# A change to a kernel

A Trainium2 kernel in raw Bass. Each change is traced through the code before it is run; then its result is given, and at the end why.

## The inputs

The reference program's inputs, by name, type and shape:

~~~text
L0_attn_x: float32 [8, 1024, 256]
L0_attn_w_qkv: float32 [768, 256]
L0_attn_w_proj: float32 [256, 256]
L0_attn_b_proj: float32 [256]
L0_ffn_gate_w: float32 [16, 256]
L0_ffn_gate_b: float32 [16]
L0_ffn_We1: float32 [16, 256, 128]
L0_ffn_be1: float32 [16, 128]
L0_ffn_We2: float32 [16, 128, 256]
L0_ffn_be2: float32 [16, 256]
L0_ffn_We3: float32 [16, 256, 128]
L0_ffn_be3: float32 [16, 128]
L0_ffn_ws1: float32 [256, 256]
L0_ffn_bs1: float32 [256]
L0_ffn_ws2: float32 [256, 256]
L0_ffn_bs2: float32 [256]
L0_ffn_ws3: float32 [256, 256]
L0_ffn_bs3: float32 [256]
~~~

## The kernel

This version passes the check below. Parts that the changes do not touch are left out, as marked.

~~~python
from contextlib import ExitStack
import numpy as np
import concourse.bass as bass
from concourse import mybir
FP32, BF16 = mybir.dt.float32, mybir.dt.bfloat16
I32, U32 = mybir.dt.int32, mybir.dt.uint32
ALU, ACT, AX = mybir.AluOpType, mybir.ActivationFunctionType, mybir.AxisListType
P = 128
BATCHES, SEQ, C = 8, 1024, 256
TOKENS = BATCHES * SEQ
NT = SEQ // P
KC = C // P
E, GROUPS, INTER = 16, 4, 128
# ... lines 14 to 22 left out
TILES = 2 * TOKENS // P + E - 1
SPARE = E * REGION
SPARE_TILES = TILES - 2 * TOKENS // P
# ... lines 26 to 38 left out
PAIRS = NT // 2
class Names:
    pass
def wait(eng, sem, count):
    if count > 0:
        eng.wait_ge(sem, count)
# ... lines 45 to 57 left out
def allocate(nc, ctx):
# ... lines 59 to 61 left out
    m.xres = sb("xres", [P, BATCHES, NT, C])
# ... lines 63 to 65 left out
    m.tile_b13 = sb("tile_b13", [P, 2, TILES])
# ... lines 67 to 80 left out
    m.before = sb("before", [P, P], BF16)
    m.rev = sb("rev", [P, E])
    m.earlier = sb("earlier", [P, GROUPS, GROUPS])
# ... lines 84 to 91 left out
    m.work = sb("work", [P, 4 * HALF])
# ... lines 93 to 95 left out
    m.rstd = sb("rstd", [P, NT])
# ... lines 97 to 127 left out
    m.slots = sb("slots", [P, XS, 2, NT], U32)
# ... lines 129 to 142 left out
    m.rev_of = sb("rev_of", [P, TILES])
    m.is_expert = sb("is_expert", [P, TILES])
    m.rf = sb("rf", [P, SLOTS, 2])
    m.half_bs2 = sb("half_bs2", [P, C])
# ... lines 147 to 159 left out
    m.bank = [ctx.enter_context(nc.psum_tensor(f"bank{i}", [P, 512], FP32)) for i in range(8)]
    m.xs = [part.rearrange("p (i r) -> p i r", i=NT)
            for part in (m.rows[:, 0:NT * ROW], m.rows[:, NT * ROW:2 * NT * ROW], m.att[:, 0:NT * ROW])]
# ... lines 163 to 166 left out
    def part(at, n, width):
        return m.rows[:, at:at + n * width].rearrange("p (n w) -> p n w", n=n)
    m.rin = part(0, SLOTS, ROW)
    m.rT = part(SLOTS * ROW, RB, C)
    m.rgT = part(SLOTS * ROW + RB * C, RB, P)
    m.rw13 = m.att[:, 0:RB * KC * C].rearrange("p (n w) -> p n w", n=RB)
    m.rsilu = m.att[:, RB * KC * C:RB * (KC * C + P)].rearrange("p (n w) -> p n w", n=RB)
    m.ry = m.xn
    m.table = m.att[0:1, NT * ROW:NT * ROW + 2 * TQ].bitcast(I32)
    m.gT = m.work[:, :].rearrange("p (g m n) -> p g m n", g=2, m=2)
    m.silu = sb("silu", [P, 2, HALF])
    m.kq = m.work[:, :].rearrange("p (i n) -> p i n", i=NT)
    m.ylq = m.rows[:, 0:YSLOTS * 4 * C].rearrange("p (s k n) -> p s k n", s=YSLOTS, k=2)
    m.m_sb = m.rows[:, YSLOTS * 4 * C:YSLOTS * 4 * C + KC * C].rearrange("p (c n) -> p c n", c=KC)
# ... lines 181 to 187 stand in the diff
def part_of(n):
    if n == 0:
        return 0, "up", 0
    b, k = divmod(n - 1, 6)
# ... lines 192 to 199 stand in the diff
    s = Names()
    s.passed = sem("waits_passed")
    s.pool_steps, s.dve_steps = sem("pool_steps"), sem("dve_steps")
    s.bias_loaded, s.bias_split, s.bias_bounced = sem("bias_loaded"), sem("bias_split"), sem("bias_bounced")
    s.rows_zeroed, s.bias_placed = sem("rows_zeroed"), sem("bias_placed")
    s.x_in = [sem(f"x_in{b}") for b in range(BATCHES)]
    s.weights_in, s.experts_in, s.att_weights_in = sem("ffn_weights_in"), sem("experts_in"), sem("att_weights_in")
    s.spare_out, s.setup_done = sem("spare_out"), sem("setup_done")
    s.stats_ready, s.rstd_ready, s.nmr_ready = sem("stats_ready"), sem("rstd_ready"), sem("nmr_ready")
    s.xn_half, s.xT_ready, s.xT_copied = sem("xn_half"), sem("xT_ready"), sem("xT_copied")
    s.logits_ready, s.shift_ready, s.exp_ready = sem("logits_ready"), sem("shift_ready"), sem("exp_ready")
    s.sel_ready, s.rank_ready, s.rank_read = sem("sel_ready"), sem("rank_ready"), sem("rank_read")
# ... lines 212 to 231 left out
    s.q_ready, s.q_copied, s.q_scaled = sem("q_ready"), sem("q_copied"), sem("q_scaled")
    s.qT_ready, s.qT_copied = sem("qT_ready"), sem("qT_copied")
    s.ay_ready, s.ay_added = sem("ay_ready"), sem("ay_added")
    s.routed_in = [sem(f"routed_in{n}") for n in range(YSLOTS)]
    s.f_loaded = [sem(f"f_loaded{n}") for n in range(FSLOTS)]
    s.f_added, s.f_stored = sem("f_added"), sem("f_stored")
    ffn_loads = ((m.gate_w[:], d.gate_w), (m.gate_b[:], d.gate_b), (m.ws1[:], d.ws1), (m.ws3[:], d.ws3),
                 (m.ws2[:], d.ws2), (m.bs1[:], d.bs1), (m.bs3[:], d.bs3))
    expert_loads = ((m.w13[:], d.w13), (m.w2[:], d.w2), (m.b13[0:E, :], d.be13))
    att_loads = ((m.w_qkv, d.w_qkv), (m.w_proj, d.w_proj))
    nb = NBIAS // P
    bias_f, bias_r = m.xn[:, 0, 0:nb], m.xn[:, 1, 0:nb]
# ... lines 244 to 250 stand in the diff
    gram_ps = (g_ps, ctx_ps)
    def x_tiles(b, i, n):
        return m.xres[:, b, i:i + n, :].rearrange("p i c -> p (i c)")
    def piece(n):
        b, h = divmod(n, PIECES)
        return x_tiles(b, h * NT // PIECES, NT // PIECES)
    def routed(t):
        return 0 <= t < TILES
    with nc.Block() as block:
        @block.sync
        def _(sp):
            xv = d.x.rearrange("b (p j) c -> b p (j c)", p=P)
            def load_x(b):
                sp.dma_start(m.xres[:, b, :, :].rearrange("p j c -> p (j c)"), xv[b]).then_inc(s.x_in[b], 16)
            def pads(L):
                sp.wait_ge(s.pads_ready, L + 1)
                _, starts = nc.values_load_multi_w_load_instructions(
                    m.pad_to[0:1, :], engines=(sp.engine,), min_val=0, max_val=SPARE - P,
                    skip_runtime_bounds_check_because="a region holds a row for every token and a tile more")
                for start in starts:
                    sp.dma_start(d.xg[bass.ds(start, P), :], m.pad[:]).then_inc(s.padded, 16)
            def load_rows(L):
# ... lines 273 to 276 left out
                for i in range(TILES):
                    t = L * TILES + i
                    wait(sp, s.rT_ready, t + 1 - SLOTS)
                    wait(sp, s.rmeta_ready, t + 1 - SLOTS)
# ... lines 281 to 287 left out
            sp.dma_start(m.half_bs2[:], d.biases[BS2:BS2 + C].rearrange("(o c) -> o c", o=1).to_broadcast([P, C])
# ... lines 289 to 311 left out
            for n in range(BATCHES * PAIRS):
                b, h = divmod(n, PAIRS)
                wait(sp, s.combined, n - YSLOTS + 1)
                sp.dma_start(m.ylq[:, n % YSLOTS], yv[b][:, :, 2 * h * C:2 * (h + 1) * C]
                             ).then_inc(s.routed_in[n % YSLOTS], 16)
            pads(1)
            load_rows(1)
            all_routed(1)
            for n in range(BATCHES * PIECES):
                b, h = divmod(n, PIECES)
                wait(sp, s.f_added, 2 * (n - FSLOTS + 1))
                sp.dma_start(m.yf[n % FSLOTS], yv[b][:, :, h * PIECE:(h + 1) * PIECE]).then_inc(s.f_loaded[n % FSLOTS], 16)
        @block.tensor
        def _(pe):
            def transpose(r, n):
# ... lines 327 to 334 stand in the diff
                last.then_inc(s.xT_ready, 1)
            def gate(r, i):
                xnT = m.xnTs[r % BATCHES % XS]
                if i == 0:
                    pe.wait_ge(s.xT_copied, 4 * r + 4)
                    wait(pe, s.shift_ready, r)
                for c in range(KC):
                    last = nc.tensor.matmul(logits_ps[:, i * E:(i + 1) * E], xnT[:, c, i * P:(i + 1) * P],
                                            m.gate_w[:, c, :], start=c == 0, stop=c == KC - 1)
                if i == NT - 1:
                    last.then_inc(s.logits_ready, 1)
            def gate_tiles(r, tiles):
                for i in tiles:
                    gate(r, i)
            def up(r, u, between):
                g, mi = divmod(u, 2)
                xnT = m.xnTs[r % BATCHES % XS]
                pe.wait_ge(s.xT_copied, 4 * r + 2 * g + 2)
                wait(pe, s.gated_ready, 4 * r + u - 1)
                if r == BATCHES and u == 0:
                    pe.wait_ge(s.ay_added, PAIRS * BATCHES)
                    pe.wait_ge(s.qT_copied, PAIRS * BATCHES)
                if r % BATCHES == BATCHES - 1 and u == 3:
                    pe.wait_ge(s.rgated_ready, TILES * (r // BATCHES + 1))
                    pe.wait_ge(s.ry_scaled, TILES * (r // BATCHES + 1))
# ... lines 360 to 367 left out
            def down(r, g, between):
# ... lines 369 to 371 left out
                if r % BATCHES == BATCHES - 1 and g == 0:
                    pe.wait_ge(s.ry_scaled, TILES * (r // BATCHES + 1))
                for j in range(2):
                    wait(pe, s.y_added, PAIRS * r + 2 * g + j - 1)
# ... lines 376 to 378 left out
                                                    m.gT[:, g, mi, t * P:(t + 1) * P], m.ws2[:, mi, :],
                                                    start=mi == 0, stop=mi == KC - 1)
                        if t % 2:
                            last.then_inc(s.y_ready, 1)
                        between(t)
            def shared(L, n, between=lambda j: None):
                b, kind, k = part_of(n)
                if b == BATCHES:
                    return
                if kind == "up":
                    up(L * BATCHES + b, k, between)
                else:
# ... lines 391 to 398 stand in the diff
                                            m.sel[:, i:i + 1, :].to_broadcast([P, NT - i, E]),
                                            start=False, stop=i == NT - 1)
                last.then_inc(s.rank_ready, 1)
# ... lines 402 to 407 stand in the diff
                last.then_inc(s.rows_ready, 1)
            def tile_biases(L):
                if L == 0:
                    pe.wait_ge(s.experts_in, 16 * len(expert_loads))
                pe.wait_ge(s.is_expert_ready, L + 1)
                for n in range(2):
                    last = nc.tensor.matmul(logits_ps[:, n * TILES:(n + 1) * TILES],
                                            m.b13[0:E, n * INTER:(n + 1) * INTER], m.is_expert[0:E, :],
                                            start=True, stop=True)
                last.then_inc(s.tile_b13_ready, 1)
            def route(L):
# ... lines 419 to 452 stand in the diff
                        tables(L)
                    if n == TAIL[4]:
                        tile_biases(L)
            def expert_at(i):
                _, (loaded,) = nc.values_load_multi_w_load_instructions(
                    m.table[0:1, i:i + 1], engines=(pe.engine,), min_val=0, max_val=(E - 1) * C,
                    skip_runtime_bounds_check_because="the table's making bounds them")
                return loaded
            def experts(L):
                pe.wait_ge(s.tile_b13_copied, L + 1)
                if L == 0:
# ... lines 464 to 466 left out
                for i in range(-2, TILES + 2):
                    t = L * TILES + i
                    if routed(i + 2):
                        a = t + 2
                        pe.wait_ge(s.rows_in[a % SLOTS], 16 * (a // SLOTS) + 16)
                        wait(pe, s.rT_copied, a - 1)
# ... lines 473 to 476 left out
                    if routed(i):
                        pe.wait_ge(s.rw13_copied, t + 1)
                        pe.wait_ge(s.rT_copied, t + 1)
                        wait(pe, s.rgated_ready, t + 1 - RB)
# ... lines 481 to 487 left out
                    if routed(i - 2):
# ... lines 489 to 491 left out
                        wait(pe, s.ry_scaled, y + 1 - RB)
# ... lines 493 to 497 left out
            def a_transpose(b, n):
                g, c = divmod(n, KC)
                pe.wait_ge(s.a_xn_half, 2 * b + g + 1)
                wait(pe, s.a_xT_copied, 4 * b + n - 1)
                if b == 0 and n == 0:
                    pe.wait_ge(s.rT_copied, TILES)
# ... lines 504 to 507 left out
            def keys(b, i):
                pe.wait_ge(s.a_xT_copied, 4 * b + (2 if i < PAIRS else 4))
                wait(pe, s.k_copied, NT * b + i - 1)
# ... lines 511 to 516 left out
            def gram(b, i):
                pe.wait_ge(s.k_copied, NT * b + i + 1)
                if i == 0:
                    wait(pe, s.ay_added, PAIRS * b)
# ... lines 521 to 527 left out
            def queries(b, p):
                if p < 2:
                    wait(pe, s.qT_copied, PAIRS * (b - 1) + p + 3)
# ... lines 531 to 590 left out
            for n in HELD:
                shared(0, n)
# ... lines 593 to 597 left out
            for b in range(BATCHES):
                more = b + 1 < BATCHES
# ... lines 600 to 610 left out
                for p in range(PAIRS):
# ... lines 612 to 614 left out
                    if more:
                        a_transpose(b + 1, p)
                    elif p < 2:
                        transpose(BATCHES, 2 * p)
                        transpose(BATCHES, 2 * p + 1)
                    else:
                        gate_tiles(BATCHES, range(4 * p - 8, 4 * p - 4))
                if more:
# ... lines 623 to 627 left out
            for n in HELD:
                shared(1, n)
        @block.scalar
        def _(act):
            def normalise(r):
                b = r % BATCHES
                act.wait_ge(s.nmr_ready, r + 1)
                if b >= XS or r >= BATCHES:
                    act.wait_ge(s.scattered[b % XS], rows_sent(r // BATCHES, b - XS))
                if r == BATCHES:
                    act.wait_ge(s.combined, BATCHES * PAIRS)
                if r == BATCHES + 1:
                    act.wait_ge(s.ay_ready, BATCHES * PAIRS)
                for i in range(NT):
                    last = nc.scalar.activation(m.xs[b % XS][:, i, 0:C], m.xres[:, b, i, :], ACT.Identity,
                                                bias=m.nmr[:, i:i + 1], scale=m.rstd[:, i:i + 1])
                    if i % PAIRS == PAIRS - 1:
                        last.then_inc(s.xn_half, 1)
            def copy_xT(r, n):
# ... lines 647 to 650 left out
                elif r == 0:
                    act.wait_ge(s.bias_bounced, 16)
                elif r == BATCHES:
                    act.wait_ge(s.g_ready, BATCHES)
                elif r > BATCHES:
                    act.wait_ge(s.ay_ready, BATCHES * PAIRS)
                nc.scalar.copy(m.xnTs[r % BATCHES % XS][:, c, g * HALF:(g + 1) * HALF], xT_ps[:]).then_inc(s.xT_copied, 1)
            def shared(L, n):
                b, kind, u = part_of(n)
                if b == BATCHES or kind == "down":
                    return
                mi = u % 2
                act.wait_ge(s.h1_ready, 4 * (L * BATCHES + b) + u + 1)
                nc.scalar.activation(m.silu[:, mi, :], h1_ps[mi][:], ACT.Silu,
                                     bias=m.bs1[:, mi:mi + 1]).then_inc(s.silu_ready, 1)
            def exponentials(r):
                act.wait_ge(s.shift_ready, r + 1)
                nc.scalar.activation(m.ex[:], m.sh[:], ACT.Exp).then_inc(s.exp_ready, 1)
            def meta(r):
                b = r % BATCHES
                xs = m.xs[b % XS]
                act.wait_ge(s.weights_ready, r + 1)
                nc.scalar.copy(xs[:, :, C:C + 1], m.tok[:, b, :].rearrange("p (i o) -> p i o", o=1))
                nc.scalar.copy(xs[:, :, C + 1:C + 3], m.rr[:].rearrange("p k i -> p i k"))
                nc.scalar.copy(xs[:, :, C + 3:C + 5], m.weight[:].rearrange("p k i -> p i k")).then_inc(s.meta_written, 1)
            def route(L):
                for b in range(BATCHES):
# ... lines 678 to 697 stand in the diff
                    shared(L, n + 2)
                    if more:
                        copy_xT(r + 1, 1)
                        copy_xT(r + 1, 2)
# ... lines 702 to 710 stand in the diff
            def expert_at(i):
                _, (loaded,) = nc.values_load_multi_w_load_instructions(
                    m.table[0:1, i:i + 1], engines=(act.engine,), min_val=0, max_val=(E - 1) * C,
                    skip_runtime_bounds_check_because="the table's making bounds them")
                return loaded
            def experts(L):
                act.wait_ge(s.tile_b13_copied, L + 1)
                if L == 0:
                    act.wait_ge(s.experts_in, 16 * len(expert_loads))
                for i in range(-2, TILES):
                    t = L * TILES + i
                    if routed(i + 2):
                        a = t + 2
                        act.wait_ge(s.rT_ready, a + 1)
                        wait(act, s.rh_ready, a + 1 - RB)
# ... lines 726 to 728 left out
                    if routed(i):
                        act.wait_ge(s.rh_ready, t + 1)
                        wait(act, s.rgated_ready, t + 1 - RB)
                        nc.scalar.activation(m.rsilu[:, t % RB, :], rh_ps[t % RB][:, 0:P], ACT.Silu,
                                             bias=m.tile_b13[:, 0, i:i + 1]).then_inc(s.rsilu_ready, 1)
            def a_normalise(b, tiles):
                act.wait_ge(s.a_nmr_ready, b + 1)
                wait(act, s.g_ready, b)
                for i in tiles:
                    last = nc.scalar.activation(m.xn[:, i, :], m.xres[:, b, i, :], ACT.Identity,
                                                bias=m.nmr[:, i:i + 1], scale=m.rstd[:, i:i + 1])
                    if i % PAIRS == PAIRS - 1:
                        last.then_inc(s.a_xn_half, 1)
            def a_copy_xT(b, n):
                g, c = divmod(n, KC)
                act.wait_ge(s.a_xT_ready, 4 * b + n + 1)
                wait(act, s.q_ready, PAIRS * b)
# ... lines 746 to 748 left out
            def relu_k(b, i):
                act.wait_ge(s.k_ready, NT * b + i + 1)
                wait(act, s.qT_ready, PAIRS * (b - 1) + i // 2 + 1)
# ... lines 752 to 760 left out
            def copy_qT(b, p):
                act.wait_ge(s.qT_ready, PAIRS * b + p + 1)
                wait(act, s.ay_ready, PAIRS * b + p - 1)
                nc.scalar.copy(m.qT_sb[:, p % 2, :], q_ps[p % 2][:]).then_inc(s.qT_copied, 1)
            act.dma_start(m.xres[:, 0, :, :].rearrange("p j c -> p (j c)"),
# ... lines 766 to 768 left out
            normalise(0)
# ... lines 770 to 774 left out
            for n in HELD:
                shared(0, n)
# ... lines 777 to 779 left out
            for b in range(BATCHES):
                more = b + 1 < BATCHES
# ... lines 782 to 790 left out
                if more:
                    a_normalise(b + 1, range(0, 4))
                relu_q(b, 2)
                if more:
                    a_normalise(b + 1, range(4, 6))
                relu_q(b, 3)
                if more:
                    a_normalise(b + 1, range(6, 8))
                else:
                    normalise(BATCHES)
                act.wait_ge(s.mixer_ready, b + 1)
                nc.scalar.copy(m.m_sb.rearrange("p c n -> p (c n)"), g_ps[:]).then_inc(s.mixer_copied, 1)
                for p in range(PAIRS):
                    copy_qT(b, p)
                    if more:
                        a_copy_xT(b + 1, p)
                    elif p < 2:
# ... lines 808 to 811 left out
            for n in HELD:
                shared(1, n)
# ... lines 814 to 820 left out
        def _(dve):
# ... lines 822 to 827 left out
            def stats(b, tiles):
                for i in tiles:
                    last = nc.vector.bn_stats(m.stat[:, i, :], m.xres[:, b, i, :])
                ch.did(last)
            def aggregate(ready):
# ... lines 833 to 836 left out
                nc.vector.tensor_scalar(m.ve[:], m.mv[:, :, 1], LN_EPS, None, ALU.add).then_inc(ready, 1)
# ... lines 838 to 843 left out
            def negate_mean(r):
                dve.wait_ge(s.rstd_ready, r + 1)
                wait(dve, s.xn_half, 2 * r)
                nc.vector.scalar_tensor_tensor(m.nmr[:], m.mv[:, :, 0], -1.0, m.rstd[:], ALU.mult,
                                               ALU.mult).then_inc(s.nmr_ready, 1)
                dve.wait_ge(s.nmr_ready, r + 1)
            def choose(scores_ap, best, k):
                ch.then(TR(best[:], scores_ap, AX.X, ALU.max))
                ch.then(TT(m.e1[:], scores_ap, per_tile(best[:]), ALU.is_equal))
                yield
                ch.then(TT(m.e1[:], m.e1[:], per_expert(m.rev), ALU.mult))
                ch.then(TR(m.rr[:, k], m.e1[:], AX.X, ALU.max))
                yield
                ch.then(TT(m.chosen[:, k], per_expert(m.rev), per_tile(m.rr[:, k]), ALU.is_equal))
            def slots(r):
                b = r % BATCHES
                dve.wait_ge(s.rank_ready, r + 1)
                ch.did(TT(m.pos[:], ranks[:, 0:NT, :], per_expert(m.carry), ALU.add))
                ch.settle()
                TT(m.carry[:], m.carry[:], ranks[:, NT, :], ALU.add).then_inc(s.rank_read, 1)
                yield
                for k in range(2):
                    last = TT(m.prod[:, k], m.chosen[:, k], m.pos[:], ALU.mult)
                ch.then(last)
                yield
                ch.then(TR(m.slot_f[:].rearrange("p k i -> p (k i)"), m.prod[:].rearrange("p k i e -> p (k i) e"),
                           AX.X, ALU.add))
                if b >= XS or r >= BATCHES:
                    dve.wait_ge(s.scattered[b % XS], rows_sent(r // BATCHES, b - XS))
                nc.vector.tensor_copy(m.slots[:, b % XS], m.slot_f[:]).then_inc(s.slots_ready, 1)
                dve.wait_ge(s.rank_read, r + 1)
                yield
            def stats_work(r):
                b = r % BATCHES
                if r < BATCHES:
                    dve.wait_ge(s.x_in[b], 16)
                for q in range(4):
                    stats(b, range(2 * q, 2 * q + 2))
                    yield
                aggregate(s.stats_ready)
# ... lines 884 to 892 stand in the diff
                TT(m.sh[:], logits, per_tile(m.mx[:]), ALU.subtract).then_inc(s.shift_ready, 1)
                yield
                dve.wait_ge(s.exp_ready, r + 1)
                ch.then(TR(m.sm[:], m.ex[:], AX.X, ALU.add))
                ch.then(nc.vector.reciprocal(m.rs[:], m.sm[:]))
                yield
                ch.then(TT(m.pr[:], m.ex[:], per_tile(m.rs[:]), ALU.mult))
                ch.then(TT(m.sc[:], m.pr[:], per_expert(m.gate_b), ALU.add))
                yield
                pairs = m.sc[:].rearrange("p i (g u v) -> p (i g) u v", u=2, v=2)
                ch.did(TT(m.hi[:], pairs[:, :, :, 0], pairs[:, :, :, 1], ALU.max))
                ch.then(TT(m.lo[:], pairs[:, :, :, 0], pairs[:, :, :, 1], ALU.min))
# ... lines 905 to 907 left out
                yield
                ch.then(TT(m.t2[:], m.mn[:], m.ml[:], ALU.max))
                ch.then(TT(m.gs[:], m.t1[:], m.t2[:], ALU.add))
                yield
# ... lines 912 to 916 left out
                yield
                ch.then(TT(m.eq[:], m.eq[:], earlier, ALU.mult))
                ch.then(TT(m.gt[:], m.gt[:], m.eq[:], ALU.add))
                yield
                ch.then(TR(m.rk[:], m.gt[:], AX.X, ALU.add))
# ... lines 922 to 927 left out
                yield
                wait(dve, s.meta_written, r)
                yield from choose(m.ms[:], m.m1, 0)
                ch.then(nc.vector.scalar_tensor_tensor(
                    m.ms2[:].rearrange("p i e -> p (i e)"), m.chosen[:, 0].rearrange("p i e -> p (i e)"), -3e38,
                    m.ms[:].rearrange("p i e -> p (i e)"), ALU.mult, ALU.add))
                yield
                yield from choose(m.ms2[:], m.m2, 1)
                TT(m.sel[:, 0:NT, :], m.chosen[:, 0], m.chosen[:, 1], ALU.add).then_inc(s.sel_ready, 1)
                yield
                for k in range(2):
                    last = nc.vector.scalar_tensor_tensor(
                        m.prod[:, k].rearrange("p i e -> p (i e)"), m.chosen[:, k].rearrange("p i e -> p (i e)"), 0.5,
                        m.pr[:].rearrange("p i e -> p (i e)"), ALU.mult, ALU.mult)
                ch.then(last)
                TR(m.weight[:].rearrange("p k i -> p (k i)"), m.prod[:].rearrange("p k i e -> p (k i) e"), AX.X,
# ... lines 944 to 954 stand in the diff
                ch.then(nc.vector.tensor_scalar(m.ci[:], m.nt[:], float(P - 1), None, ALU.add))
                ch.then(nc.vector.tensor_scalar(m.cs[:], m.ci[:], 7, None, ALU.arith_shift_right))
                ch.then(nc.vector.tensor_copy(m.nt[:], m.cs[:]))
                yield
                ch.did(nc.vector.tensor_scalar(m.delta[:], m.nt[:], float(-P), float(REGION), ALU.mult, ALU.add))
                a, b_, step = m.nt, m.inc_a, 1
                while step < E:
                    ch.did(nc.vector.tensor_copy(b_[:, 0:step], a[:, 0:step]))
                    ch.then(TT(b_[:, step:], a[:, step:], a[:, 0:E - step], ALU.add))
                    a, b_, step = b_, (m.inc_b if b_ is m.inc_a else m.inc_a), 2 * step
                    yield
# ... lines 966 to 968 left out
                ch.did(TR(m.tabr[:], m.past[:], AX.X, ALU.add))
                ch.then(TT(m.past_d[:], m.past[:], m.delta[:].rearrange("p (o e) -> p o e", o=1).to_broadcast([P, 2, E]),
                           ALU.mult))
                yield
                ch.did(nc.vector.tensor_scalar(m.tabf[:, 0:2], m.tabr[:], float(E - 1), float(C), ALU.min, ALU.mult))
                ch.then(TR(m.first[:], m.past_d[:], AX.X, ALU.add))
                nc.vector.scalar_tensor_tensor(m.tabf[:, 2:4], m.tile_no[:], float(P), m.first[:], ALU.mult,
                                               ALU.add).then_inc(s.table_ready, 1)
                dve.wait_ge(s.table_ready, L + 1)
                yield
            def table_rows(L):
                dve.wait_ge(s.rows_ready, L + 1)
                nc.vector.tensor_copy(m.table, xT_ps[0:1, :])
                ch.then(nc.vector.tensor_scalar(m.rev_of[:], xT_ps[:, 0:TILES], -1.0 / C, float(E), ALU.mult, ALU.add))
                nc.vector.tensor_tensor(m.is_expert[:], m.rev_of[:], m.rev_part[:, 0:1].to_broadcast([P, TILES]),
                                        ALU.is_equal).then_inc(s.is_expert_ready, 1)
            def tile_biases(L):
                dve.wait_ge(s.tile_b13_ready, L + 1)
                nc.vector.tensor_copy(m.tile_b13[:].rearrange("p n t -> p (n t)"),
                                      logits_ps[:, 0:2 * TILES]).then_inc(s.tile_b13_copied, 1)
            def gated(r, u):
# ... lines 990 to 992 left out
                wait(dve, s.y_ready, PAIRS * (r - 1) + 2 * g + 2)
                if r == BATCHES:
                    dve.wait_ge(s.qT_ready, BATCHES * PAIRS)
                nc.vector.scalar_tensor_tensor(m.gT[:, g, mi, :], h3_ps[mi][:], m.bs3[:, mi:mi + 1], m.silu[:, mi, :],
                                               ALU.add, ALU.mult).then_inc(s.gated_ready, 1)
            def add_shared(r, p):
# ... lines 999 to 1002 left out
                nc.vector.scalar_tensor_tensor(x, y_ps[p % 2][:], 0.5, x, ALU.mult, ALU.add).then_inc(s.y_added, 1)
            def shared(L, n, work, steps):
                b, kind, k = part_of(n)
                r = L * BATCHES + b
                if b == BATCHES or kind == "up":
                    for _ in range(steps):
                        next(work, None)
                    if b < BATCHES:
                        gated(r, k)
                    return
                for j in range(2):
                    add_shared(r, 2 * k + j)
                    for _ in range(steps * j // 2, steps * (j + 1) // 2):
                        next(work, None)
            def route(L):
                for b in range(BATCHES):
                    r = L * BATCHES + b
                    work = route_work(r)
                    n = FIRST[b]
                    if b == 0:
                        for _ in work:
                            pass
                        shared(L, n, iter(()), 0)
                        shared(L, n + 1, iter(()), 0)
                        for _ in slots(r):
                            pass
# ... lines 1029 to 1045 stand in the diff
                    if n == TAIL[2]:
                        for _ in work:
                            pass
                        table_rows(L)
                    if n == TAIL[4]:
                        tile_biases(L)
            def flags(i, t):
                n = t % SLOTS
                r, flag = m.rin[:, n, :], m.rf[:, n, :]
                dve.wait_ge(s.rows_in[n], 16 * (t // SLOTS) + 16)
                wait(dve, s.rows_out[n], 16 * (t // SLOTS))
                ch.did(TT(flag, r[:, C + 1:C + 3], m.rev_of[:, i:i + 1].to_broadcast([P, 2]), ALU.is_equal))
            def places(t):
# ... lines 1059 to 1061 left out
                nc.vector.tensor_scalar(m.rdest[:, n:n + 1], flag[:, 1:2], float(TOKENS), r[:, C:C + 1], ALU.mult, ALU.add)
                ch.did(nc.vector.tensor_scalar(m.rw0[:, n:n + 1], flag[:, 0:1], r[:, C + 3:C + 4], None, ALU.mult))
            def row_weight(t):
# ... lines 1065 to 1067 left out
                nc.vector.scalar_tensor_tensor(m.rw[:, n:n + 1], flag[:, 1:2], r[:, C + 4:C + 5], m.rw0[:, n:n + 1],
                                               ALU.mult, ALU.add).then_inc(s.rmeta_ready, 1)
            def experts(L):
                for i in range(-1, TILES + 2):
                    t = L * TILES + i
                    if routed(i + 1):
                        flags(i + 1, t + 1)
                    if routed(i):
                        dve.wait_ge(s.rsilu_ready, t + 1)
                        wait(dve, s.ry_ready, t + 1 - RB)
                        nc.vector.scalar_tensor_tensor(
                            m.rgT[:, t % RB, :], rh_ps[t % RB][:, P:2 * P], m.tile_b13[:, 1, i:i + 1],
                            m.rsilu[:, t % RB, :], ALU.add, ALU.mult).then_inc(s.rgated_ready, 1)
                    if routed(i + 1):
                        places(t + 1)
                    if routed(i - 2):
# ... lines 1084 to 1087 left out
                        wait(dve, s.rows_out[n], 16 * (y // SLOTS))
# ... lines 1089 to 1092 left out
            def combine(b, h):
# ... lines 1094 to 1099 left out
                ch.then(TT(x, x, y[:, 0, :], ALU.add))
                TT(x, x, y[:, 1, :], ALU.add).then_inc(s.combined, 1)
                dve.wait_ge(s.combined, n + 1)
                stats(b, range(2 * h, 2 * h + 2))
            def a_negate_mean(b):
                dve.wait_ge(s.a_rstd_ready, b + 1)
                wait(dve, s.a_xn_half, 2 * b)
                nc.vector.scalar_tensor_tensor(m.nmr[:], m.mv[:, :, 0], -1.0, m.rstd[:], ALU.mult,
                                               ALU.mult).then_inc(s.a_nmr_ready, 1)
                dve.wait_ge(s.a_nmr_ready, b + 1)
            def sum_keys(b, h):
                dve.wait_ge(s.k_copied, NT * b + 4 * h + 4)
                wait(dve, s.ksum_spread, b)
                TR(m.ksum_part[:, h, :], m.kq[:, 4 * h:4 * h + 4, :].rearrange("p i n -> p n i"), AX.X,
                   ALU.add).then_inc(s.ksum_ready, 1)
            def mask(b):
                dve.wait_ge(s.ctx_ready, b + 1)
                wait(dve, s.mixer_ready, b)
# ... lines 1118 to 1120 left out
            def scale(b, p):
# ... lines 1122 to 1126 left out
                ch.then(TR(m.den[:], m.prod_q.rearrange("p (h d) -> p h d", d=HD), AX.X, ALU.add))
                ch.then(nc.vector.tensor_scalar(m.den[:], m.den[:], EPS, None, ALU.add))
# ... lines 1129 to 1133 left out
            def add(b, p):
                dve.wait_ge(s.ay_ready, PAIRS * b + p + 1)
                x = x_tiles(b, 2 * p, 2)
                TT(x, x, ay_ps[p % 2][:], ALU.add).then_inc(s.ay_added, 1)
# ... lines 1138 to 1151 left out
            negate_mean(0)
            route_stats(1)
            negate_mean(1)
# ... lines 1155 to 1157 left out
            for n in HELD:
                shared(0, n, iter(()), 0)
# ... lines 1160 to 1163 left out
            for b in range(BATCHES):
                more = b + 1 < BATCHES
                if more:
# ... lines 1167 to 1171 left out
                if more:
# ... lines 1173 to 1175 left out
                else:
                    negate_mean(BATCHES)
# ... lines 1178 to 1180 left out
                if more:
# ... lines 1182 to 1185 left out
                add(b, 0)
                scale(b, 3)
                for p in range(1, PAIRS):
                    add(b, p)
            ch.then(nc.vector.tensor_copy(m.carry[:], m.region0[:]))
            negate_mean(BATCHES + 1)
            route(1)
            experts(1)
            for n in HELD:
                shared(1, n, iter(()), 0)
            dve.wait_ge(s.bias_added, 2 * LAYERS)
            for n in range(BATCHES * PIECES):
                x, y = piece(n), m.yf[n % FSLOTS]
                dve.wait_ge(s.f_loaded[n % FSLOTS], 16 * (n // FSLOTS + 1))
                TT(x, x, y[:, 0, :], ALU.add).then_inc(s.f_added, 1)
                dve.wait_ge(s.f_added, 2 * n + 1)
                TT(x, x, y[:, 1, :], ALU.add).then_inc(s.f_added, 1)
        @block.gpsimd
        def _(pool):
            ch = Chain(pool, s.pool_steps)
            small = dict(allow_small_or_imprecise_dtypes=True)
            def rstd(r):
                pool.wait_ge(s.stats_ready, r + 1)
                wait(pool, s.xn_half, 2 * r)
                apart(pool, s.passed)
                nc.gpsimd.tensor_tensor(m.rstd[:], m.ve[:], m.minus_half[:], ALU.pow).then_inc(s.rstd_ready, 1)
            def a_rstd(b):
                pool.wait_ge(s.a_stats_ready, b + 1)
                wait(pool, s.a_xn_half, 2 * b)
# ... lines 1215 to 1223 stand in the diff
                if b >= 2 and k == 0:
                    pool.wait_ge(s.y_added, PAIRS * (r - 1))
                for i in range(NT):
                    nc.gpsimd.indirect_dma_start(
# ... lines 1228 to 1234 stand in the diff
                    pool.wait_ge(s.meta_written, r + 1)
                    pool.wait_ge(s.slots_ready, r + 1)
                    apart(pool, s.passed)
# ... lines 1238 to 1247 stand in the diff
                    t = L * TILES + i
                    n = t % SLOTS
                    pool.wait_ge(s.ry_scaled, t + 1)
                    pool.wait_ge(s.rmeta_ready, t + 1)
                    apart(pool, s.passed)
                    nc.gpsimd.indirect_dma_start(
                        out=d.yt, out_offset=bass.IndirectOffsetOnAxis(ap=m.rdest[:, n:n + 1], axis=0),
                        in_=m.ry[:, n, :], in_offset=None,
# ... lines 1256 to 1264 stand in the diff
            ch.did(nc.gpsimd.memset(m.ones3[:], 0.0))
            ch.did(nc.gpsimd.memset(m.before[:], 0.0))
            ch.did(nc.gpsimd.memset(m.earlier[:], 0.0))
            ch.did(nc.gpsimd.memset(m.head_mask[:], 1.0))
            ch.did(nc.gpsimd.memset(m.ones_f[:], 1.0))
            ch.did(nc.gpsimd.memset(m.pad[:], 0.0))
            ch.did(nc.gpsimd.iota(m.rev[:], [[-1, E]], base=E, channel_multiplier=0, **small))
            ch.did(nc.gpsimd.iota(m.region0[:], [[REGION, E]], base=0, channel_multiplier=0, **small))
            ch.did(nc.gpsimd.iota(m.rev_part[:], [[1, 1]], base=E, channel_multiplier=-1, **small))
            ch.did(nc.gpsimd.iota(m.tile_no[:], [[P, 2]], base=0, channel_multiplier=1, **small))
            ch.did(nc.gpsimd.iota(m.tok[:], [[SEQ, BATCHES], [1, NT]], base=0, channel_multiplier=NT, **small))
            ch.settle()
# ... lines 1277 to 1280 left out
            ch.did(nc.gpsimd.affine_select(out=m.before[:], in_=m.before[:], compare_op=ALU.is_ge, fill=1.0,
# ... lines 1282 to 1294 left out
            ch.then(nc.gpsimd.tensor_scalar(m.half_bs2[:], m.half_bs2[:], 0.5, None, ALU.mult))
            last_row = pool.to_reg(2 * TOKENS - 1)
            rstd(0)
            rstd(1)
            rstd(2)
# ... lines 1300 to 1303 left out
            rstd(BATCHES)
            rstd(BATCHES + 1)
# ... lines 1306 to 1334 left out
def kernel(**inputs):
    import concourse.bacc as _bacc
    from concourse.bass_utils import run_bass_kernel_spmd as _run
# ... lines 1338 to 1369 left out
~~~

## The check

Each version is built for the chip and then run in the instruction-level simulator with its race detector on. The run must end, and the outputs must be finite and agree with the reference within bounds. A version can fail by a data race, a semaphore race, a deadlock, NaN or inf, wrong values, a read of memory that it has not written, or a refusal by the build. The simulator fills memory that was never written with NaN and refuses most reads of bytes that still belong to an earlier tile.

## Change 1, to the kernel above

~~~diff
--- before.py
+++ after.py
@@ -181,7 +181,7 @@
     m.ksum_part = m.rows[:, YSLOTS * 4 * C + KC * C:YSLOTS * 4 * C + 2 * KC * C].rearrange("p (h n) -> p h n", h=2)
     return m
 PARTS = 6 * BATCHES + 1
-FIRST = (0, 5, 9, 14, 18, 23, 27, 32, 37)
+FIRST = (0, 2, 7, 12, 17, 22, 27, 32, 37)
 TAIL = range(37, 45)
 HELD = range(45, PARTS)
 XS_USES = tuple(len(range(k, BATCHES, XS)) for k in range(XS))
@@ -192,8 +192,10 @@
     return ((b, "up", 1), (b, "up", 2), (b, "down", 0), (b, "up", 3), (b + 1, "up", 0), (b, "down", 1))[k]
 def slot_uses(L, n):
     return len(range(n, TILES * (L + 1), SLOTS))
-BIAS_PARTS = [(b, i, c) for b in reversed(range(BATCHES)) for i in range(NT) for c in (0, P)
-              if b >= BATCHES - 2 or i >= 4 or c]
+REST = [(b, i, c) for b in reversed(range(BATCHES)) for i in range(NT) for c in (0, P)
+        if b >= BATCHES - 2 or i >= 4 or c]
+WIDE = 2 * len(REST) - TILES
+BIAS_PARTS = [(b, i, c, P) for b, i, c in REST[:WIDE]] + [(b, i, c + h, 64) for b, i, c in REST[WIDE:] for h in (0, 64)]
 def rows_sent(L, b):
     return 16 * 2 * NT * (L * XS_USES[b % XS] + b // XS + 1)
 def program(nc, m, d, sem):
@@ -244,7 +246,8 @@
     bias_p = m.xn[:, 2, :].bitcast(BF16)[:, 0:3 * nb].rearrange("p (k n) -> p k n", k=3)
     xT_ps, logits_ps, y_ps, h1_ps, h3_ps = m.bank[0], m.bank[1], m.bank[2:4], m.bank[4:6], m.bank[6:8]
     logits = logits_ps[:, 0:NT * E].rearrange("p (i e) -> p i e", e=E)
-    ranks = xT_ps[:, 0:(NT + 1) * E].rearrange("p (i e) -> p i e", e=E)
+    rank_ps = logits_ps[:, NT * E:(2 * NT + 1) * E]
+    ranks = rank_ps.rearrange("p (i e) -> p i e", e=E)
     rT_ps, ry_ps, rh_ps = m.bank[0:2], (m.bank[2], m.bank[3], m.bank[7]), m.bank[4:4 + RB]
     axT_ps, k_ps, g_ps, q_ps, ctx_ps = m.bank[0:2], m.bank[2:4], m.bank[4], m.bank[5:7], m.bank[7]
     ay_ps = (ctx_ps, g_ps)
@@ -327,8 +330,6 @@
                 g, c = divmod(n, KC)
                 pe.wait_ge(s.xn_half, 2 * r + g + 1)
                 wait(pe, s.xT_copied, 4 * r + n)
-                if n == 0:
-                    wait(pe, s.rank_read, r - 1)
                 for j in range(4):
                     last = nc.tensor.transpose(xT_ps[:, j * P:(j + 1) * P],
                                                m.xs[r % BATCHES % XS][:, 4 * g + j, c * P:(c + 1) * P], m.ident[:])
@@ -391,8 +392,8 @@
                     down(L * BATCHES + b, k, between)
             def rank(r):
                 pe.wait_ge(s.sel_ready, r + 1)
-                pe.wait_ge(s.xT_copied, 4 * (r + 1 if r % BATCHES == BATCHES - 1 else r + 2))
-                nc.tensor.matmul(xT_ps[:, 0:(NT + 1) * E], m.before[:],
+                wait(pe, s.rank_read, r)
+                nc.tensor.matmul(rank_ps, m.before[:],
                                  m.sel[:].rearrange("p i e -> p (i e)"), start=True, stop=False)
                 for i in range(NT):
                     last = nc.tensor.matmul(ranks[:, i + 1:, :], m.ones_b[:],
@@ -402,6 +403,7 @@
             def tables(L):
                 pe.wait_ge(s.table_ready, L + 1)
                 pe.wait_ge(s.rank_read, BATCHES * (L + 1))
+                pe.wait_ge(s.xT_copied, 4 * BATCHES * (L + 1))
                 for n in range(4):
                     last = nc.tensor.matmul(xT_ps[:, n * P:(n + 1) * P], m.tabf[:, n:n + 1].to_broadcast([P, P]),
                                             m.ident[:], start=True, stop=True)
@@ -419,34 +421,28 @@
                 for b in range(BATCHES):
                     r = L * BATCHES + b
                     more = b + 1 < BATCHES
-                    def gate_pair(j):
-                        gate(r, 2 * j)
-                        gate(r, 2 * j + 1)
-                    def first_half(j):
-                        if more and j % 2 == 0:
-                            transpose(r + 1, j // 2)
-                    def second_half(j):
-                        if more and j % 2 == 0:
-                            transpose(r + 1, 2 + j // 2)
-                    n = FIRST[b]
                     if b == 0:
                         if L == 0:
                             gate_tiles(r, range(NT))
-                        shared(L, n)
-                        shared(L, n + 1)
+                        shared(L, 0)
+                        shared(L, 1)
                         for j in range(4):
                             transpose(r + 1, j)
                         rank(r)
-                        for j in range(n + 2, FIRST[1]):
-                            shared(L, j)
+                        gate_tiles(r + 1, range(NT))
                         continue
-                    shared(L, n, gate_pair)
-                    shared(L, n + 1)
-                    shared(L, n + 2, first_half)
-                    shared(L, n + 3, second_half)
-                    if n + 4 < FIRST[b + 1]:
-                        shared(L, n + 4)
+                    def transposes(at):
+                        return lambda j: transpose(r + 1, at[j]) if more and j in at else None
+                    def gates(j):
+                        if more:
+                            gate_tiles(r + 1, (2 * j, 2 * j + 1))
+                    n = FIRST[b]
+                    shared(L, n)
+                    shared(L, n + 1, transposes({1: 0}))
+                    shared(L, n + 2, transposes({1: 1, 3: 2}))
+                    shared(L, n + 3, transposes({1: 3}))
                     rank(r)
+                    shared(L, n + 4, gates)
                 for n in TAIL:
                     shared(L, n)
                     if n == TAIL[2]:
@@ -678,20 +674,19 @@
                     r = L * BATCHES + b
                     more = b + 1 < BATCHES
                     n = FIRST[b]
-                    if more:
+                    if b == 0:
                         normalise(r + 1)
-                    if b == 0:
                         exponentials(r)
                         shared(L, n)
                         shared(L, n + 1)
                         for j in range(4):
                             copy_xT(r + 1, j)
                         meta(r)
-                        for j in range(n + 2, FIRST[1]):
-                            shared(L, j)
                         continue
+                    exponentials(r)
+                    if more:
+                        normalise(r + 1)
                     shared(L, n)
-                    exponentials(r)
                     shared(L, n + 1)
                     if more:
                         copy_xT(r + 1, 0)
@@ -702,9 +697,8 @@
                     shared(L, n + 3)
                     if more:
                         copy_xT(r + 1, 3)
-                    if n + 4 < FIRST[b + 1]:
-                        shared(L, n + 4)
                     meta(r)
+                    shared(L, n + 4)
                 for n in TAIL:
                     shared(L, n)
             w13 = m.w13[:].rearrange("p (c n) -> p c n", c=KC)
@@ -884,9 +878,7 @@
                 yield
             def route_work(r):
                 b = r % BATCHES
-                if b > 1:
-                    yield from slots(r - 1)
-                if b + 2 < BATCHES and r != BATCHES:
+                if r == 0:
                     yield from stats_work(r + 2)
                 dve.wait_ge(s.logits_ready, r + 1)
                 ch.then(TR(m.mx[:], logits, AX.X, ALU.max))
@@ -944,11 +936,11 @@
                    ALU.add).then_inc(s.weights_ready, 1)
                 dve.wait_ge(s.weights_ready, r + 1)
                 yield
-                if b + 2 < BATCHES and r != BATCHES:
+                if r == 0:
                     negate_mean(r + 2)
-                yield
+                elif b + 2 < BATCHES and b:
+                    yield from stats_work(r + 2)
             def table_work(L):
-                yield from slots(BATCHES * L + BATCHES - 1)
                 nc.vector.tensor_copy(m.pad_to[:], m.carry[:]).then_inc(s.pads_ready, 1)
                 ch.then(TT(m.nt[:], m.carry[:], m.region0[:], ALU.subtract))
                 yield
@@ -1029,17 +1021,19 @@
                         if L:
                             for _ in stats_work(r + 2):
                                 pass
-                        for j in range(n + 2, FIRST[1]):
-                            shared(L, j, iter(()), 0)
                         if L:
                             negate_mean(r + 2)
                         continue
-                    shared(L, n, work, (3 if b > 1 else 0) + (5 if b + 2 < BATCHES else 0) + 1)
-                    others = FIRST[b + 1] - n - 1
-                    for j in range(others):
-                        shared(L, n + 1 + j, work, 17 // others + 1)
+                    shared(L, n, work, 6)
+                    for j in range(1, 4):
+                        shared(L, n + j, work, 5)
                     for _ in work:
                         pass
+                    for _ in slots(r):
+                        pass
+                    shared(L, n + 4, iter(()), 0)
+                    if b + 2 < BATCHES:
+                        negate_mean(r + 2)
                 work = table_work(L)
                 for n in TAIL:
                     shared(L, n, work, 5)
@@ -1215,9 +1209,9 @@
                 apart(pool, s.passed)
                 nc.gpsimd.tensor_tensor(m.rstd[:], m.ve[:], m.minus_half[:], ALU.pow).then_inc(s.a_rstd_ready, 1)
             def add_bias(part):
-                b, i, c = part
-                x = m.xres[:, b, i, c:c + P]
-                return nc.gpsimd.tensor_tensor(x, x, m.half_bs2[:, c:c + P], ALU.add)
+                b, i, c, width = part
+                x = m.xres[:, b, i, c:c + width]
+                return nc.gpsimd.tensor_tensor(x, x, m.half_bs2[:, c:c + width], ALU.add)
             def scatter(r, k):
                 b = r % BATCHES
                 xs = m.xs[b % XS]
@@ -1228,7 +1222,7 @@
                         out=d.xg, out_offset=bass.IndirectOffsetOnAxis(ap=m.slots[:, b % XS, k, i:i + 1], axis=0),
                         in_=xs[:, i, :], in_offset=None).then_inc(s.scattered[b % XS], 16)
                     if b >= 2 and i % 4 == 3:
-                        add_bias((b - 2, 2 * k + i // 4, 0))
+                        add_bias((b - 2, 2 * k + i // 4, 0, P))
             def route(L):
                 for b in range(BATCHES):
                     r = L * BATCHES + b
@@ -1238,10 +1232,8 @@
                     scatter(r, 0)
                     if r == BATCHES:
                         rstd(r + 2)
-                    elif b + 3 < BATCHES:
-                        rstd(r + 3)
                     scatter(r, 1)
-                    if r == BATCHES:
+                    if b + 3 < BATCHES:
                         rstd(r + 3)
             def experts(L):
                 for i in range(TILES):
@@ -1256,9 +1248,8 @@
                         bounds_check=last_row, oob_is_err=False).then_inc(s.rows_out[n], 16)
                     if i == 0:
                         pool.wait_ge(s.y_added, PAIRS * (BATCHES * L + 7))
-                    if i < len(BIAS_PARTS):
-                        last = add_bias(BIAS_PARTS[i])
-                    if i in (2 * NT - 1, len(BIAS_PARTS) - 1):
+                    last = add_bias(BIAS_PARTS[i])
+                    if i in (2 * NT - 1, TILES - 1):
                         last.then_inc(s.bias_added, 1)
             ch.did(nc.gpsimd.memset(m.minus_half[:], -0.5))
             ch.did(nc.gpsimd.memset(m.ident[:], 0.0))
~~~

### Trace

1. The hunks in order.
 - `FIRST` becomes (0,2,7,...,32,37).
 - `BIAS_PARTS` gains a width and is built from `REST` and `WIDE`.
 - `ranks` moves from bank 0 to bank 1, into `logits_ps[:, 128:272]`.
 - `transpose` loses its wait on `rank_read`.
 - `rank` loses its wait on `xT_copied` and gains `wait(pe, s.rank_read, r)`; `tables` gains an `xT_copied` wait.
 - PE `route` places the gates of r+1 after `rank(r)`, and transposes at chosen j.
 - ACT `route` runs `exponentials(r)` before `normalise(r+1)`, and `meta` before part n+4.
 - DVE `route_work`, `table_work` and `route` place `slots(r)` at the end of block b, with stats and `negate_mean(r+2)` moved.
 - Pool: `add_bias` takes a width, `rstd(r+3)` comes after `scatter(r, 1)`, and a bias part runs for every tile.

2. Are all shared parts still covered once? Block 0 runs parts 0 and 1. Block 1 runs 2..6, block 2 runs 7..11, and block 7 runs 32..36. `TAIL` starts at 37. There is no gap and no repeat.

3. Do the bias counts fit? `TILES` = 16384/128 + 15 = 143. `REST` holds 2·16 = 32 entries for b 7 and 6, and 12 for each of six others, 72; together 104. `WIDE` = 208 − 143 = 65, so there are 65 + 2·39 = 143 parts, and `BIAS_PARTS[i]` ends at i = 142. The first 16 are all of b = 7, matching the increment at i = 15. The halves c and c+64 cover each remaining block once. The scatter still adds tiles 0..3 at c = 0 with width P for b−2, the set `REST` excludes. These parts close by count.

4. Does anything hang on the rstd chain? Take b = 1 in layer 0. DVE ends `route_work(1)` with `stats_work(3)`, giving `stats_ready` = 4. Pool waits for that in `rstd(3)` after `scatter(0, 1)`, and also for `xn_half` 6, which ACT gives in `normalise(2)` of the same block; `nmr_ready` = 3 for it came from r = 0. DVE calls `negate_mean(3)` after slots and part 6. For r = 8 `rstd(10)` stays between the scatters, and `rstd(11)` follows. Pool's `scatter(r)` needs `y_added` 4(r−1), whose last down is part 6r−6: part 36 for b = 7, inside block 7, and part 6 for r = 2, in block 1. No cycle appears.

5. Can a transpose block? `transpose(r+1, 2)` at j = 3 of part n+2 needs copy 1, which ACT makes after `shared(L, n+2)`. If that part is an up, ACT needs its `h1_ready`. The lines with the matmul order inside `up` are left out; part n+3 needs only copies behind parts already issued. The printed lines show no cycle.

6. Is bank 0 still protected? Ranks no longer live there, so the dropped `rank_read` wait guarded nothing that remains in it. `tables` writes bank 0 after `xT_copied` 8·4·(L+1), so every copy out is done. Closed.

7. Is the accumulation in bank 1 safe? `rank` writes columns 128..271, inside 512. Its first matmul uses `start=True`, which by the Trainium skill's PSUM page clears bits over the bank, not data. Its nine matmuls run without a gate between them. A gate runs c = 0, 1 without interruption. Finished data survives the other's clear, so the values stay right.

8. Who else touches bank 1 while ranks are read? DVE reads in `slots(r)`: `TT(m.pos[:], ranks[:, 0:NT, :], ...)` and `TT(m.carry[:], ..., ranks[:, NT, :], ...).then_inc(s.rank_read, 1)`, after `rank_ready` r+1. PE writes columns 0..127 of bank 1 in `gate(r+1, i)`.

9. Run r = 0. PE does `rank(0)`, whose last matmul increments `rank_ready` to 1, and then at once `gate_tiles(r + 1, range(NT))`. `gate(1, 0)` waits for `xT_copied` 8 and `shift_ready` 1. The transposes were issued before `rank(0)`, so 8 arrives once ACT makes its fourth copy, with no dependence on DVE's slots. `shift_ready` 1 comes from `m.sh`, long before `sel_ready` 1. `rank_read` is not among the gate's waits.

10. Does another wait order it by accident? `wait(pe, s.rank_read, r)` stands in the next `rank`, after the gates. The logits read by DVE are guarded by `shift_ready`, but that is the logits half, not the ranks half. So the 16 gate matmuls write bank 1 over the interval in which DVE reads 128 and then 16 rank columns per partition.

11. A middle trip, r = 1. Part n+4 = 6 is `down(0, 1)` with `gates` as `between`. Its printed waits are `y_added` 1 and 2, both met by `down(0, 0)`, part 3, which DVE handles before `slots(1)`. Again nothing holds `gate(2, 0)` until `rank_read` is 2. At r = 2 part 11 is `up(2, 0)`, waiting for `gated_ready` 4·2 − 1 = 7, produced in DVE part 10 before `slots(2)`. The same holds up to r = 6; for r = 7 `more` is false.

12. Is disjointness of columns enough? The Trainium skill's PSUM page says a TensorE write and a VectorE read of one bank and quadrant at the same time raise a collision, even at disjoint columns, and that reads can return wrong data; a guard must be per bank. Both operands span all 128 partitions. Formerly ranks lay in bank 0 and gates in bank 1, so this pair never met.

13. Weighing: counts, the rstd chain, bank 0 and accumulation hold. The pair of gate writes and rank reads in bank 1 has no ordering, begins in the first batch, and overlaps on the natural schedule because both follow `rank(0)` immediately. The forecast is a PSUM bank conflict reported as a data race. The remaining doubt is whether the detector judges by bank or by bytes.

Verdict before the run: it fails with a data race (chance of passing: 24 in 100).

### Result

The version failed with a data race.

~~~text
PsumBankConflict: PSUM bank conflict (core 0): PE WRITE(bank1) and the earlier DVE READ(bank1) both use PSUM bank 1, partitions 0-31, and nothing orders them: the earlier instruction is DVE instruction #102 and engine PE is only synchronized with DVE instructions through #94.
Prior Instruction I-21137 : DVE TensorTensor wait:S[dve_steps]>=46 out=[dt.float32@carry_set:[[16, 128], [1, 16]]] in=[dt.float32@carry_set:[[16, 128], [1, 16]], dt.float32@bank1_set+256:[[512, 128], [1, 16]]] op=AluOpType.add  update:S[rank_read]++1
Current Instruction I-5366 :  PE Matmult wait:S[shift_ready]>=1 out=[dt.float32@bank1_set:[[512, 128], [1, 16]]] in=[dt.float32@gate_w_set:[[32, 128], [1, 16]], dt.float32@xnT_set:[[2048, 128], [1, 128]]] start_tensor_calc=True stop_tensor_calc=False tile_size=(128, 128) tile_position=(0, 0) 
~~~

## Trying a fix

Steps 9 to 12 already found this fault. The prior instruction, DVE #102 (I-21137), is the `m.carry` add in `slots`; the current one, I-5366, is a `gate` matmul holding only `shift_ready` >= 1. `gate(r, 0)` must supply a wait for `rank_read` r, covering every caller.

~~~diff
--- before.py
+++ after.py
@@ -340,4 +340,5 @@
                     pe.wait_ge(s.xT_copied, 4 * r + 4)
                     wait(pe, s.shift_ready, r)
+                    wait(pe, s.rank_read, r)
                 for c in range(KC):
                     last = nc.tensor.matmul(logits_ps[:, i * E:(i + 1) * E], xnT[:, c, i * P:(i + 1) * P],
~~~

`rank_read` reaches r on the `m.carry` add of `slots(r - 1)`, after `ch.settle()` has covered the `m.pos` read, so both reads precede the gates of r. The main risk is a deadlock. DVE runs `slots` before part n + 4, and PE issues `rank` before it, so no cycle shows; the increment also precedes the wait on `scattered`. A hidden fault in the moved stats or the left-out lines remains possible, but passing is likelier. Chance of passing: 82 in 100.

The patched version passed the check.

The patched version passed; it was not run on a chip. The patch cures the fault: `gate(r, 0)` now waits until the ranks of r - 1 are read, in both layers. It gives up the overlap of those reads with the next gates. The wait on `rank_read` in `rank(r)` becomes redundant, since `gate(r, 0)` comes earlier on PE. Ranks could instead go back to bank 0, with the old waits. "holding only `shift_ready`" fits the printed instruction; `gate` also waits for `xT_copied`.

## Why change 1 failed

The rule that decides the case is in the message and on the Trainium skill's PSUM page: two engines conflict by bank and quadrant, even at disjoint columns. Before the change `ranks` lay in bank 0 and the gates wrote bank 1. The `xT_copied` wait in `rank` and the `rank_read` wait in `transpose` kept bank 0 in order.

A chip would be harmed if the accesses overlap, which is likely here: the page gives wrong reads and status 1004 (not run).

The trace in hindsight. The forecast was right, and by the true cause. Steps 8 to 10 decided it, and step 12 supplied the bank rule.

Step 1 is false for block 0 in its line on ACT: there `normalise(r + 1)` still comes before `exponentials(r)`, and `meta(r)` ends the block. Nothing in the verdict rests on it.

Step 11 is false in "produced in DVE part 10": `gated_ready` 7 comes from batch 1, up 2, which is part 8; part 10 gives 8. Both precede `slots(2)`, so the conclusion stands.

Step 5 rested on the left-out matmul order inside `up`, and step 11 also depends on left-out lines of `up` and `down`. The patched version ran to the end, so neither hides a deadlock in it.

The doubt in step 13, whether the detector judges by bank or by bytes, is settled: by bank and partitions. The conflict was reported for the first batch. For later batches it follows from the printed waits, as far as `up` and `down` are printed, and the one wait in `gate` covers them all.

To carry over. When a result moves into a PSUM bank that another matmul stream writes, check that each later write by that stream to the same bank and quadrant is ordered after the last read of the moved result, by a wait of its own or through an earlier one, even where the columns are disjoint.
